# Counting the PSUM seeding matmuls in the group-summed semaphores, with the waits on them renumbered

A Trainium2 kernel in raw Bass, reviewed for correctness before it was run.

## The reference

~~~python
import numpy as np
import jax
import jax.numpy as jnp
def _softmax(x, axis=-1):
    return jax.nn.softmax(x, axis=axis)
def _gelu(x):
    return jax.nn.gelu(x, approximate=True)
def _silu(x):
    return jax.nn.silu(x)
def _sigmoid(x):
    return jax.nn.sigmoid(x)
def _layernorm(x, axis=-1, eps=1e-05):
    m = jnp.mean(x, axis=axis, keepdims=True)
    v = jnp.var(x, axis=axis, keepdims=True)
    return (x - m) / jnp.sqrt(v + eps)
def _scatter_add(tgt, idx, src, axis=0):
    return tgt.at[idx].add(src)
def _segment_sum(src, seg, n):
    return jax.ops.segment_sum(src, seg, n)
kernel_name = 'mk_gnn_resnorm_d2_gnn_r32_482ac2'
def setup_inputs(seed: int=0):
    np.random.seed(seed)
    _w = jnp.asarray
    def _rec_inputs():
        import jax
        import jax.numpy as jnp
        _gk = jax.random.key(seed)
        x = 8.953e-05 + 1 * jax.random.normal(jax.random.fold_in(_gk, 1), (3125, 16), jnp.float32)
        _s = jax.random.randint(jax.random.fold_in(_gk, 2), (50000,), 0, 3125, jnp.int32)
        _d = jax.random.randint(jax.random.fold_in(_gk, 3), (50000,), 0, 3125, jnp.int32)
        _loop = jnp.arange(3125, dtype=jnp.int32)
        src = jnp.concatenate([_s, _d, _loop])
        dst = jnp.concatenate([_d, _s, _loop])
        _o = jnp.argsort(dst, stable=True)
        src = src[_o]
        dst = dst[_o]
        edge_attr_3 = -1.09012e-05 + 0.99985 * jax.random.normal(jax.random.fold_in(_gk, 11), (103125, 3), jnp.float32)
        edge_attr_48 = -3.69585e-06 + 0.999911 * jax.random.normal(jax.random.fold_in(_gk, 12), (103125, 48), jnp.float32)
        edge_type_8 = jax.random.randint(jax.random.fold_in(_gk, 14), (103125,), 0, 8, jnp.int32)
        return (x, src, dst, edge_attr_3, edge_attr_48, edge_type_8)
    x, src, dst, edge_attr_3, edge_attr_48, edge_type_8 = _rec_inputs()
    def _L0_gnn_setup():
        import jax, jax.numpy as jnp
        import numpy as np
        NS, NV = (16, 4)
        EPS = 1e-05
        N_NODES, N_EDGES = (1250, 12500)
        def _bn_scalar(x, g, b):
            m = x.mean(0)
            v = ((x - m) ** 2).mean(0)
            return (x - m) / jnp.sqrt(v + EPS) * g + b
        def _seg_mean(x, idx, n):
            s = jax.ops.segment_sum(x, idx, num_segments=n)
            c = jax.ops.segment_sum(jnp.ones((idx.shape[0],), x.dtype), idx, num_segments=n)
            return s / jnp.maximum(c, 1.0)[:, None]
        def _edge_weights(edge_attr, w1, b1, w2, b2):
            h = jax.nn.relu(edge_attr @ w1 + b1)
            return h @ w2 + b2
        def _forward(node_attr, edge_attr, edge_vec, fc0_w1, fc0_b1, fc0_w2, fc0_b2, fc1_w1, fc1_b1, fc1_w2, fc1_b2, bn0_gs, bn0_bs, bn0_gv, bn1_gs, bn1_bs, edge_index):
            N = node_attr.shape[0]
            E = edge_attr.shape[0]
            src, dst = (edge_index[0], edge_index[1])
            rhat = edge_vec / (jnp.linalg.norm(edge_vec, axis=-1, keepdims=True) + 1e-12)
            sh1 = rhat * float(np.sqrt(3.0))
            w = _edge_weights(edge_attr, fc0_w1, fc0_b1, fc0_w2, fc0_b2)
            wa = w[:, :NS * NS].reshape(E, NS, NS)
            wb = w[:, NS * NS:].reshape(E, NS, NV)
            x = node_attr[dst]
            inv = float(1.0 / np.sqrt(NS))
            msg_s = jnp.einsum('ei,eij->ej', x, wa) * inv
            msg_v = jnp.einsum('ei,eij,ec->ejc', x, wb, sh1) * inv
            msg = jnp.concatenate([msg_s, msg_v.reshape(E, NV * 3)], axis=-1)
            out = _seg_mean(msg, src, N)
            s0 = _bn_scalar(out[:, :NS], bn0_gs, bn0_bs)
            v0 = out[:, NS:].reshape(N, NV, 3)
            vn = jnp.sqrt((v0 ** 2).mean(axis=(0, 2)) + EPS)
            v0 = v0 / vn[None, :, None] * bn0_gv[None, :, None]
            w = _edge_weights(edge_attr, fc1_w1, fc1_b1, fc1_w2, fc1_b2)
            wa = w[:, :NS * NS].reshape(E, NS, NS)
            wb = w[:, NS * NS:].reshape(E, NV, NS)
            s = s0[dst]
            v = v0[dst]
            path_a = jnp.einsum('ei,eij->ej', s, wa)
            path_b = jnp.einsum('eic,ec,eij->ej', v, sh1, wb) * float(1.0 / np.sqrt(3.0))
            msg = (path_a + path_b) * float(1.0 / np.sqrt(NS + NV))
            node1 = _seg_mean(msg, src, N)
            return _bn_scalar(node1, bn1_gs, bn1_bs)
        key = jax.random.key(seed)
        ks = jax.random.split(key, 8)
        d = 3 * NS
        wn = NS * NS + NS * NV
        g = lambda k, shape, sc: jax.random.normal(k, shape, jnp.float32) * sc
        return {'node_attr': g(ks[0], (N_NODES, NS), 1.0), 'edge_attr': g(ks[1], (N_EDGES, d), 1.0), 'edge_vec': g(ks[2], (N_EDGES, 3), 1.0), 'fc0_w1': g(ks[3], (d, d), d ** (-0.5)), 'fc0_b1': jnp.zeros((d,), jnp.float32), 'fc0_w2': g(ks[4], (d, wn), d ** (-0.5)), 'fc0_b2': jnp.zeros((wn,), jnp.float32), 'fc1_w1': g(ks[5], (d, d), d ** (-0.5)), 'fc1_b1': jnp.zeros((d,), jnp.float32), 'fc1_w2': g(ks[6], (d, wn), d ** (-0.5)), 'fc1_b2': jnp.zeros((wn,), jnp.float32), 'bn0_gs': jnp.ones((NS,), jnp.float32), 'bn0_bs': jnp.zeros((NS,), jnp.float32), 'bn0_gv': jnp.ones((NV,), jnp.float32), 'bn1_gs': jnp.ones((NS,), jnp.float32), 'bn1_bs': jnp.zeros((NS,), jnp.float32), 'edge_index': jax.random.randint(ks[7], (2, N_EDGES), 0, N_NODES)}
    _L0_gnn_all = _L0_gnn_setup()
    _L0_gnn_in = {k: v for k, v in _L0_gnn_all.items() if k in ('fc0_w1', 'fc0_b1', 'fc0_w2', 'fc0_b2', 'fc1_w1', 'fc1_b1', 'fc1_w2', 'fc1_b2', 'bn0_gs', 'bn0_bs', 'bn0_gv', 'bn1_gs', 'bn1_bs')}
    del _L0_gnn_all
    def _L1_gnn_setup():
        import jax, jax.numpy as jnp
        import numpy as np
        N_NODES = 3125
        N_EDGES = 100000
        NUM_REL = 8
        def _rgcn_layer(x, src, dst, edge_type, W, root, bias):
            out = x @ root + bias
            x_src = x[src]
            for r in range(W.shape[0]):
                mask = (edge_type == r).astype(x.dtype)
                s = jax.ops.segment_sum(x_src * mask[:, None], dst, num_segments=x.shape[0])
                cnt = jax.ops.segment_sum(mask, dst, num_segments=x.shape[0])
                agg = s / jnp.clip(cnt, 1.0)[:, None]
                out = out + agg @ W[r]
            return out
        key = jax.random.key(seed)
        ks = jax.random.split(key, 9)
        x = jax.random.normal(ks[0], (N_NODES, 16), dtype=jnp.float32)
        edge_index = jax.random.randint(ks[1], (2, N_EDGES), 0, N_NODES, dtype=jnp.int32)
        edge_type = jax.random.randint(ks[2], (N_EDGES,), 0, NUM_REL, dtype=jnp.int32)
        s1 = 1.0 / np.sqrt(16.0)
        s2 = 1.0 / np.sqrt(32.0)
        W1 = jax.random.normal(ks[3], (NUM_REL, 16, 32), dtype=jnp.float32) * s1
        root1 = jax.random.normal(ks[4], (16, 32), dtype=jnp.float32) * s1
        b1 = jnp.zeros((32,), dtype=jnp.float32)
        W2 = jax.random.normal(ks[5], (NUM_REL, 32, 16), dtype=jnp.float32) * s2
        root2 = jax.random.normal(ks[6], (32, 16), dtype=jnp.float32) * s2
        b2 = jnp.zeros((16,), dtype=jnp.float32)
        return {'x': x, 'edge_index': edge_index, 'edge_type': edge_type, 'W1': W1, 'root1': root1, 'b1': b1, 'W2': W2, 'root2': root2, 'b2': b2}
    _L1_gnn_all = _L1_gnn_setup()
    _L1_gnn_in = {k: v for k, v in _L1_gnn_all.items() if k in ('W1', 'root1', 'b1', 'W2', 'root2', 'b2')}
    del _L1_gnn_all
    return {'x': x, 'src': src, 'dst': dst, 'edge_attr_3': edge_attr_3, 'edge_attr_48': edge_attr_48, 'edge_type_8': edge_type_8, 'L0_gnn_fc0_w1': _L0_gnn_in['fc0_w1'], 'L0_gnn_fc0_b1': _L0_gnn_in['fc0_b1'], 'L0_gnn_fc0_w2': _L0_gnn_in['fc0_w2'], 'L0_gnn_fc0_b2': _L0_gnn_in['fc0_b2'], 'L0_gnn_fc1_w1': _L0_gnn_in['fc1_w1'], 'L0_gnn_fc1_b1': _L0_gnn_in['fc1_b1'], 'L0_gnn_fc1_w2': _L0_gnn_in['fc1_w2'], 'L0_gnn_fc1_b2': _L0_gnn_in['fc1_b2'], 'L0_gnn_bn0_gs': _L0_gnn_in['bn0_gs'], 'L0_gnn_bn0_bs': _L0_gnn_in['bn0_bs'], 'L0_gnn_bn0_gv': _L0_gnn_in['bn0_gv'], 'L0_gnn_bn1_gs': _L0_gnn_in['bn1_gs'], 'L0_gnn_bn1_bs': _L0_gnn_in['bn1_bs'], 'L1_gnn_W1': _L1_gnn_in['W1'], 'L1_gnn_root1': _L1_gnn_in['root1'], 'L1_gnn_b1': _L1_gnn_in['b1'], 'L1_gnn_W2': _L1_gnn_in['W2'], 'L1_gnn_root2': _L1_gnn_in['root2'], 'L1_gnn_b2': _L1_gnn_in['b2']}
def reference(x, src, dst, edge_attr_3, edge_attr_48, edge_type_8, L0_gnn_fc0_w1, L0_gnn_fc0_b1, L0_gnn_fc0_w2, L0_gnn_fc0_b2, L0_gnn_fc1_w1, L0_gnn_fc1_b1, L0_gnn_fc1_w2, L0_gnn_fc1_b2, L0_gnn_bn0_gs, L0_gnn_bn0_bs, L0_gnn_bn0_gv, L0_gnn_bn1_gs, L0_gnn_bn1_bs, L1_gnn_W1, L1_gnn_root1, L1_gnn_b1, L1_gnn_W2, L1_gnn_root2, L1_gnn_b2):
    import jax
    import jax.numpy as jnp
    def _L0_gnn_ref(node_attr, edge_attr, edge_vec, fc0_w1, fc0_b1, fc0_w2, fc0_b2, fc1_w1, fc1_b1, fc1_w2, fc1_b2, bn0_gs, bn0_bs, bn0_gv, bn1_gs, bn1_bs, edge_index):
        import jax, jax.numpy as jnp
        import numpy as np
        NS, NV = (16, 4)
        EPS = 1e-05
        N_NODES, N_EDGES = (1250, 12500)
        def _bn_scalar(x, g, b):
            m = x.mean(0)
            v = ((x - m) ** 2).mean(0)
            return (x - m) / jnp.sqrt(v + EPS) * g + b
        def _seg_mean(x, idx, n):
            s = jax.ops.segment_sum(x, idx, num_segments=n)
            c = jax.ops.segment_sum(jnp.ones((idx.shape[0],), x.dtype), idx, num_segments=n)
            return s / jnp.maximum(c, 1.0)[:, None]
        def _edge_weights(edge_attr, w1, b1, w2, b2):
            h = jax.nn.relu(edge_attr @ w1 + b1)
            return h @ w2 + b2
        def _forward(node_attr, edge_attr, edge_vec, fc0_w1, fc0_b1, fc0_w2, fc0_b2, fc1_w1, fc1_b1, fc1_w2, fc1_b2, bn0_gs, bn0_bs, bn0_gv, bn1_gs, bn1_bs, edge_index):
            N = node_attr.shape[0]
            E = edge_attr.shape[0]
            src, dst = (edge_index[0], edge_index[1])
            rhat = edge_vec / (jnp.linalg.norm(edge_vec, axis=-1, keepdims=True) + 1e-12)
            sh1 = rhat * float(np.sqrt(3.0))
            w = _edge_weights(edge_attr, fc0_w1, fc0_b1, fc0_w2, fc0_b2)
            wa = w[:, :NS * NS].reshape(E, NS, NS)
            wb = w[:, NS * NS:].reshape(E, NS, NV)
            x = node_attr[dst]
            inv = float(1.0 / np.sqrt(NS))
            msg_s = jnp.einsum('ei,eij->ej', x, wa) * inv
            msg_v = jnp.einsum('ei,eij,ec->ejc', x, wb, sh1) * inv
            msg = jnp.concatenate([msg_s, msg_v.reshape(E, NV * 3)], axis=-1)
            out = _seg_mean(msg, src, N)
            s0 = _bn_scalar(out[:, :NS], bn0_gs, bn0_bs)
            v0 = out[:, NS:].reshape(N, NV, 3)
            vn = jnp.sqrt((v0 ** 2).mean(axis=(0, 2)) + EPS)
            v0 = v0 / vn[None, :, None] * bn0_gv[None, :, None]
            w = _edge_weights(edge_attr, fc1_w1, fc1_b1, fc1_w2, fc1_b2)
            wa = w[:, :NS * NS].reshape(E, NS, NS)
            wb = w[:, NS * NS:].reshape(E, NV, NS)
            s = s0[dst]
            v = v0[dst]
            path_a = jnp.einsum('ei,eij->ej', s, wa)
            path_b = jnp.einsum('eic,ec,eij->ej', v, sh1, wb) * float(1.0 / np.sqrt(3.0))
            msg = (path_a + path_b) * float(1.0 / np.sqrt(NS + NV))
            node1 = _seg_mean(msg, src, N)
            return _bn_scalar(node1, bn1_gs, bn1_bs)
        return _forward(node_attr, edge_attr, edge_vec, fc0_w1, fc0_b1, fc0_w2, fc0_b2, fc1_w1, fc1_b1, fc1_w2, fc1_b2, bn0_gs, bn0_bs, bn0_gv, bn1_gs, bn1_bs, edge_index)
    def _L1_gnn_ref(x, edge_index, edge_type, W1, root1, b1, W2, root2, b2):
        import jax, jax.numpy as jnp
        import numpy as np
        N_NODES = 3125
        N_EDGES = 100000
        NUM_REL = 8
        def _rgcn_layer(x, src, dst, edge_type, W, root, bias):
            out = x @ root + bias
            x_src = x[src]
            for r in range(W.shape[0]):
                mask = (edge_type == r).astype(x.dtype)
                s = jax.ops.segment_sum(x_src * mask[:, None], dst, num_segments=x.shape[0])
                cnt = jax.ops.segment_sum(mask, dst, num_segments=x.shape[0])
                agg = s / jnp.clip(cnt, 1.0)[:, None]
                out = out + agg @ W[r]
            return out
        src, dst = (edge_index[0], edge_index[1])
        h = _rgcn_layer(x, src, dst, edge_type, W1, root1, b1)
        h = jax.nn.relu(h)
        h = _rgcn_layer(h, src, dst, edge_type, W2, root2, b2)
        return h
    edge_index = jnp.stack([src, dst])
    x = _layernorm(x + _L0_gnn_ref(x, edge_attr_48, edge_attr_3, L0_gnn_fc0_w1, L0_gnn_fc0_b1, L0_gnn_fc0_w2, L0_gnn_fc0_b2, L0_gnn_fc1_w1, L0_gnn_fc1_b1, L0_gnn_fc1_w2, L0_gnn_fc1_b2, L0_gnn_bn0_gs, L0_gnn_bn0_bs, L0_gnn_bn0_gv, L0_gnn_bn1_gs, L0_gnn_bn1_bs, edge_index), axis=-1)
    x = _layernorm(x + _L1_gnn_ref(x, edge_index, edge_type_8, L1_gnn_W1, L1_gnn_root1, L1_gnn_b1, L1_gnn_W2, L1_gnn_root2, L1_gnn_b2), axis=-1)
    return x
_drawn_inputs = setup_inputs
def setup_inputs(seed=0):
    import zlib
    import numpy as np
    out = dict(_drawn_inputs(seed))
    spreads = {'L0_gnn_fc0_b1': (0.0, 0.1),
     'L0_gnn_fc0_b2': (0.0, 0.1),
     'L0_gnn_fc1_b1': (0.0, 0.1),
     'L0_gnn_fc1_b2': (0.0, 0.1),
     'L0_gnn_bn0_gs': (1.0, 0.2),
     'L0_gnn_bn0_bs': (0.0, 0.1),
     'L0_gnn_bn0_gv': (1.0, 0.2),
     'L0_gnn_bn1_gs': (1.0, 0.2),
     'L0_gnn_bn1_bs': (0.0, 0.1),
     'L1_gnn_b1': (0.0, 0.1),
     'L1_gnn_b2': (0.0, 0.36)}
    factors = {}
    for name, (base, spread) in spreads.items():
        noise = np.random.default_rng([zlib.crc32(name.encode()), seed]).standard_normal(out[name].shape)
        drawn = base * np.exp(spread * noise) if base else spread * noise
        out[name] = jnp.asarray(drawn.astype(out[name].dtype))
    for name, factor in factors.items():
        out[name] = (out[name] * factor).astype(out[name].dtype)
    return out
~~~

## The kernel before

This version passed the check below.

Parts that the change does not touch are left out, as marked.

~~~python
import concourse.bass as bass
from concourse import mybir
from contextlib import ExitStack
NODES, EDGES = 3125, 103125
NS, NV, NREL, HID = 16, 4, 8, 32
FD = 3 * NS
EPS = 1e-5
P = 128
TILE_G = 4
GROUP = TILE_G * P
STEPS = -(-EDGES // (2 * GROUP))
GROUPS = 2 * STEPS
TILES = GROUPS * TILE_G
LO4, LO8, LO16 = 784, 392, 196
NPAD = 4 * LO4
CH = 98
C4, C8, C16 = LO4 // CH, LO8 // CH, LO16 // CH
NQ = NPAD // CH
Y1_EACH = 2 * C8
F1 = NS + 3 * NV + 1
M1 = 4 * F1
FT = NS + 3 * NV + NREL
NW1 = (NS + NV) * NS
H1AT = 64
HROWS = FD + 1
PADS = NPAD - NODES
LOW_ACT = 3
# ... lines 28 to 32 left out
def gnn_kernel(nc, x, dst, src, typ, attr, vec, w1, fcb, w2a, w2b, bn0, bn1, rw1, rr1, rb1, rw2, rr2, rb2,
               cst16, cst32, out):
    f32, bf16, f16, i32 = mybir.dt.float32, mybir.dt.bfloat16, mybir.dt.float16, mybir.dt.int32
    ALU, ACT, AX = mybir.AluOpType, mybir.ActivationFunctionType, mybir.AxisListType.X
    ds = bass.ds
    hid_d = nc.dram_tensor("hid_d", (GROUPS, HROWS, GROUP), f32, kind="Internal").ap()
    row_d = nc.dram_tensor("row_d", (NPAD, FT), f32, kind="Internal").ap()
    cidx_d = nc.dram_tensor("cidx_d", (P, TILES), i32, kind="Internal").ap()
    y1_d = nc.dram_tensor("y1_d", (NPAD * NREL, HID), f32, kind="Internal").ap()
    y2_d = nc.dram_tensor("y2_d", (NPAD * NREL, NS), f32, kind="Internal").ap()
    ctx = ExitStack()
    with ctx:
        def sb(name, shape, dt=f32):
            return ctx.enter_context(nc.sbuf_tensor(name, shape, dt))
        def sem(name):
            return ctx.enter_context(nc.semaphore(name))
# ... lines 49 to 55 left out
        rw1_s = sb("rw1_s", [P, 8, NREL * HID])
        rr1_s = sb("rr1_s", [P, 2, 4, HID])
        rw2_s = sb("rw2_s", [P, 4, NREL * NS])
        rr2_s = sb("rr2_s", [P, 2, 8, NS])
        src_i, dst_i, typ_i = sb("src_i", [P, TILES], i32), sb("dst_i", [P, TILES], i32), sb("typ_i", [P, TILES], i32)
        cidx_i = sb("cidx_i", [P, TILES], i32)
# ... lines 62 to 77 left out
        dist = sb("dist", [P, TILE_G * P], bf16)
        ldist = sb("ldist", [P, LOW_ACT, LO8], bf16)
        ddist = sb("ddist", [P, TILE_G, LO16], bf16)
        dlow = [sb(f"dlow{b}", [P, TILE_G, LO16], bf16) for b in range(2)]
        dseg = [sb(f"dseg{b}", [P, TILE_G, P], bf16) for b in range(2)]
        stk = [sb(f"stk{b}", [P, 3, TILE_G * P], bf16) for b in range(2)]
# ... lines 84 to 93 left out
        sq = sb("sq", [P, LO4])
        zeros = sb("zeros", [P, LO8], bf16)
        cdt = sb("cdt", [P, LO16])
        st = sb("st", [P, 8])
        r2 = sb("r2", [CH, NQ, FT])
        xr = sb("xr", [CH, C8, 8 * NS])
        x1 = sb("x1", [CH, C8, 8 * NS])
        x2 = sb("x2", [CH, C8, 8 * NS])
        x1t = sb("x1t", [P, LO8])
        ht = sb("ht", [P, LO4])
        ysb = sb("ysb", [CH, C8 * 8 * NREL * HID])
        lnm, lnv, lnr = sb("lnm", [CH, NQ]), sb("lnv", [CH, NQ]), sb("lnr", [CH, NQ])
        lnd = sb("lnd", [CH, NQ, NS])
        PS = ctx.enter_context(nc.psum_tensor("PS", [P, 8, 512], f32))
        ACC, CNT, HP, WP = 0, 2, 3, 4
# ... lines 109 to 121 left out
        s_stk = [sem(f"stack_ready{n}") for n in range(4)]
        s_scat = [sem(f"group_summed{n}") for n in range(4)]
        s_z, s_u, s_t = sem("z_ready"), sem("u_ready"), sem("relation_weight")
        s_pre, s_sqrt, s_rt = sem("edge_arrays_made"), sem("norm_squared"), sem("norm_rooted")
# ... lines 126 to 132 left out
        HIGH = [(M1, K_H29, s_hi4), (P, K_H16, s_hi8), (P, K_H32, d_hi4), (P, K_H16, d_hi8)]
        LOW = [(s_lo4, LO4), (s_lo8, LO8), (d_lo4, LO4), (d_lo8, LO8)]
        MESSAGE = [F1, NS, HID, NS]
        REDUCTIONS = [5, 1, 1, 1]
# ... lines 137 to 142 left out
        def pipelined(eng, step):
            step(0, 0)
            step(1, 1)
            with eng.Fori(1, STEPS - 1) as i:
                step(2 * i, 0)
                step(2 * i + 1, 1)
            step(GROUPS - 2, 0)
            step(GROUPS - 1, 1)
        def first(g, n=2):
            return isinstance(g, int) and g < n
        def last_group(g):
            return isinstance(g, int) and g == GROUPS - 1
        def turn(g, b):
            return g // 2 + 1 if isinstance(g, int) else (g - b) // 2 + 1
        block = ctx.enter_context(nc.Block())
        @block.sync
        def _(eng):
# ... lines 160 to 166 left out
            def load_late():
# ... lines 168 to 173 left out
                for h in range(8):
                    eng.dma_start(rw1_s[h * NS:(h + 1) * NS, h, :], rw1).then_inc(s_blk, 16)
                    eng.dma_start(rr1_s[h * NS:(h + 1) * NS, h % 2, h // 2, :], rr1).then_inc(s_blk, 16)
                    eng.dma_start(rr2_s[(h // 2) * HID:(h // 2 + 1) * HID, h % 2, h, :], rr2).then_inc(s_blk, 16)
                for h in range(4):
                    eng.dma_start(rw2_s[h * HID:(h + 1) * HID, h, :], rw2).then_inc(s_blk, 16)
# ... lines 180 to 195 left out
            def pass2(g, b):
# ... lines 197 to 200 left out
                eng.dma_start(hid[b][H1AT:H1AT + HROWS, :], hid_d[at, :, :].rearrange("a k n -> k (a n)")).then_inc(s_in[1][b], 16)
            eng.wait_ge(s_w[0], 2 * GROUPS)
            groups(eng, pass2)
            eng.wait_ge(s_pre, 1)
# ... lines 205 to 231 left out
        def _(eng):
# ... lines 233 to 235 left out
            for t in (rw1_s, rw2_s):
                eng.memset(t[:, :, :], 0.0)
            for t in (rr1_s, rr2_s):
                last = eng.memset(t[:, :, :, :], 0.0)
            last.then_inc(s_zero, 1)
# ... lines 241 to 249 left out
            groups(eng, lambda g, b: gather(0, g, b, x, NS, lambda g: eng.wait_ge(s_prod[0], 2 * (g - 1))))
            eng.wait_ge(s_prod[0], 2 * GROUPS)
            eng.wait_ge(s_tab, 16)
            def used2(g):
# ... lines 254 to 256 left out
            groups(eng, lambda g, b: gather(1, g, b, row_d, FT, used2))
            used2(GROUPS + 1)
            eng.wait_ge(s_tab, 16 * (1 + C8))
            groups(eng, lambda g, b: gather(2, g, b, y1_d, HID, lambda g: eng.wait_ge(s_red[2], g - 1)))
            eng.wait_ge(s_red[2], GROUPS)
            eng.wait_ge(s_tab, 16 * (1 + C8 + C4))
            groups(eng, lambda g, b: gather(3, g, b, y2_d, NS, lambda g: eng.wait_ge(s_red[3], g - 1)))
        @block.tensor
        def _(eng):
            mm = nc.tensor.matmul
            eng.wait_ge(s_small, 80)
            def scatter(n, g, b, cols, lo, halves):
                eng.wait_ge(s_stk[n], g + 1)
                for u in range(TILE_G):
                    for part_ in range(3):
                        for half in range(halves):
                            last = mm(PS[0:cols, ACC + half, 0:LO8], stk[b][:, part_, u * cols:(u + 1) * cols],
                                      low[b][:, u, half * LO8:(half + 1) * LO8], start=False, stop=True,
                                      skip_group_check=True)
                    if n == 0:
                        last = mm(PS[:, CNT, 0:LO16], dseg[b][:, u, :], dlow[b][:, u, :], start=False, stop=True,
                                  skip_group_check=True)
                last.then_inc(s_scat[n], 1)
            def make_hidden(g, b):
                eng.wait_ge(s_in[0][b], 16 * turn(g, b))
                if not (isinstance(g, int) and g == 0):
                    eng.wait_ge(s_relu, g)
                mm(PS[0:H1AT + HROWS, HP, :], w1_s[:, :], attr_s[b][:, :], start=True, stop=True).then_inc(s_hid, 1)
            def make_weights(n, g, w2, ready):
                b_ready, b = ready
                b_ready()
                for h in range(2):
                    if not (isinstance(g, int) and g == 0):
                        eng.wait_ge(s_prod[n], 2 * g - 1 + h)
                    for u in range(2):
                        last = mm(PS[:, WP + 2 * h + u, 0:NW1], hid[b][:, (2 * h + u) * P:(2 * h + u + 1) * P],
                                  w2[:, :], start=True, stop=True)
                    last.then_inc(s_w[n], 1)
            def step1(g, b):
                make_weights(0, g, w2a_s, (lambda: eng.wait_ge(s_relu, g + 1), b))
                if not last_group(g):
                    make_hidden(g + 1, 1 - b)
                if not first(g):
                    scatter(0, g - 2, b, M1, LO4, 2)
            eng.wait_ge(s_node, 1)
            for half in range(2):
                mm(PS[:, ACC + half, 0:LO8], zeros[:, 0:P], zeros[:, 0:LO8], start=True, stop=True, skip_group_check=True)
            mm(PS[:, CNT, 0:LO16], zeros[:, 0:P], zeros[:, 0:LO16], start=True, stop=True, skip_group_check=True)
            make_hidden(0, 0)
            pipelined(eng, step1)
            for g in (GROUPS - 2, GROUPS - 1):
                scatter(0, g, g % 2, M1, LO4, 2)
            pe = [0]
            def done(ins):
                pe[0] += 1
                ins.then_inc(s_pe, 1)
            eng.wait_ge(s_late, 80)
            eng.wait_ge(s_node, 3)
            for half in range(2):
                last = mm(PS[0:M1, HP + half, 0:LO8], k(Q_CNT, M1, M1), acc[0:M1, half * LO8:(half + 1) * LO8],
                          start=True, stop=True)
            done(last)
            eng.wait_ge(s_node, NODE_SUM1)
            done(mm(PS[0:M1, 5, 0:1], k(Q_SUM, M1, M1), st[0:M1, 0:1], start=True, stop=True))
            eng.wait_ge(s_node, NODE_SQ1)
            done(mm(PS[0:M1, 6, 0:1], k(Q_SQ, M1, M1), st[0:M1, 2:3], start=True, stop=True))
            for half in range(2):
                last = mm(PS[:, 7, 0:LO8], k(Q_B0 + half * P, P, M1), rec[0:M1, half * LO8:(half + 1) * LO8],
                          start=half == 0, stop=half == 1)
            done(last)
            eng.wait_ge(s_node, NODE_BN1)
            for c in range(C4):
                last = nc.tensor.transpose(PS[0:CH, c // 4, (c % 4) * M1:(c % 4 + 1) * M1],
                                           acc[0:M1, c * CH:(c + 1) * CH], k(Q_ID, M1, M1))
            for c in range(C16):
                last = nc.tensor.transpose(PS[0:CH, 2, c * P:(c + 1) * P], cdt[:, c * CH:(c + 1) * CH], k(Q_ID, P))
            done(last)
            eng.wait_ge(s_node, NODE_ROWS1)
            mm(PS[:, ACC, 0:LO8], zeros[:, 0:P], zeros[:, 0:LO8], start=True, stop=True, skip_group_check=True)
            def step2(g, b):
                make_weights(1, g, w2b_s, (lambda: eng.wait_ge(s_in[1][b], 16 * turn(g, b)), b))
                if not first(g):
                    scatter(1, g - 2, b, P, LO8, 1)
            groups(eng, step2)
            for g in (GROUPS - 2, GROUPS - 1):
                scatter(1, g, g % 2, P, LO8, 1)
            eng.wait_ge(s_node, NODE_SUM2)
            done(mm(PS[:, 5, 0:1], k(Q_S16, P), st[:, 0:1], start=True, stop=True))
            eng.wait_ge(s_node, NODE_SQ2)
            done(mm(PS[:, 6, 0:1], k(Q_S16, P), st[:, 2:3], start=True, stop=True))
            eng.wait_ge(s_node, NODE_BN2)
            for c in range(C8):
                last = nc.tensor.transpose(PS[0:CH, 2, c * P:(c + 1) * P], acc[:, c * CH:(c + 1) * CH], k(Q_ID, P))
            done(last)
            eng.wait_ge(s_node, NODE_X1)
            for c in range(C8):
                last = nc.tensor.transpose(PS[:, 3, c * CH:(c + 1) * CH], x1[:, c, :], k(Q_ID, CH, CH))
            done(last)
            eng.wait_ge(s_node, NODE_X1T)
            eng.wait_ge(s_blk, 16 * 28)
            for half in range(2):
                mm(PS[:, ACC + half, 0:LO8], rr1_s[:, half, :, :].rearrange("p h f -> p (h f)"), x1t[:, :],
                   start=True, stop=True, skip_group_check=True)
            for n in range(4 * C8):
                if n >= 4:
                    eng.wait_ge(s_yact if n % 2 else s_ysb, n // 2 - 1)
                done(mm(PS[0:CH, 4 + n % 4, :], x1t[:, (n // 4) * CH:(n // 4 + 1) * CH],
                        rw1_s[:, 2 * (n % 4):2 * (n % 4) + 2, :].rearrange("p h r -> p (h r)"), start=True, stop=True))
            groups(eng, lambda g, b: scatter(2, g, b, P, LO4, 2))
            eng.wait_ge(s_act, ACT_H)
            for half in range(2):
                mm(PS[:, 2, 0:LO8], rr2_s[:, half, :, :].rearrange("p h f -> p (h f)"),
                   ht[:, half * LO8:(half + 1) * LO8], start=half == 0, stop=half == 1, skip_group_check=True)
            for n in range(C4):
                eng.wait_ge(s_yact if n % 2 else s_ysb, Y1_EACH + n // 2 - 1)
                done(mm(PS[0:CH, 4 + n % 4, :], ht[:, n * CH:(n + 1) * CH], rw2_s[:, :, :].rearrange("p h r -> p (h r)"),
                        start=True, stop=True))
            def scatter4(g, b):
                eng.wait_ge(s_stk[3], g + 1)
                for u in range(TILE_G):
                    for part_ in range(3):
                        last = mm(PS[:, 2, 0:LO8], stk[b][:, part_, u * P:(u + 1) * P], low[b][:, u, 0:LO8],
                                  start=False, stop=True, skip_group_check=True)
                last.then_inc(s_scat[3], 1)
            groups(eng, scatter4)
            eng.wait_ge(s_node, NODE_B2)
            for c in range(C8):
                last = nc.tensor.transpose(PS[0:CH, 3, c * P:(c + 1) * P], acc[:, c * CH:(c + 1) * CH], k(Q_ID, P))
            done(last)
            assert pe[0] == PE_OUT
        @block.scalar
        def _(eng):
            act = nc.scalar.activation
            shf = sh[:, :, :].rearrange("p t c -> p (t c)")
            eng.wait_ge(s_edge, 64)
            act(shf, early[:, 0:3 * TILES], ACT.Square).then_inc(s_rt, 1)
            eng.wait_ge(s_sqrt, 2)
            act(norm[:, :], norm[:, :], ACT.Sqrt).then_inc(s_rt, 1)
            eng.wait_ge(s_small, 80)
            def tile(g, u):
                return ds(g * TILE_G + u, 1) if not isinstance(g, int) else slice(g * TILE_G + u, g * TILE_G + u + 1)
            def distances(n, g):
                cols, kcol, hi = HIGH[n]
                if not first(g, 1):
                    eng.wait_ge(s_mask[n], g)
                eng.sem_inc(s_hold, 1)
                for u in range(TILE_G):
                    last = act(dist[:, u * cols:(u + 1) * cols], k16[:, kcol:kcol + cols], ACT.Abs,
                               bias=hi[:, tile(g, u)], scale=-1.0)
                    if n == 0:
                        last = act(ddist[:, u, :], k16[:, K_IOTA:K_IOTA + LO16], ACT.Abs,
                                   bias=d_lo16[:, tile(g, u)], scale=-1.0)
                    if n == 1 and u < LOW_ACT:
                        last = act(ldist[:, u, :], k16[:, K_IOTA:K_IOTA + LO8], ACT.Abs,
                                   bias=s_lo8[:, tile(g, u)], scale=-1.0)
                last.then_inc(s_dif[n], 1)
            def masks(n, g, b):
                cols = HIGH[n][0]
                if not first(g):
                    eng.wait_ge(s_scat[n], g - 1)
                eng.wait_ge(s_dif[n], g + 1)
                if n == 0:
                    act(dlow[b][:, :, :], ddist[:, :, :], ACT.Relu, bias=1.0, scale=-1.0)
                if n == 1:
                    act(low[b][:, 0:LOW_ACT, 0:LO8], ldist[:, :, :], ACT.Relu, bias=1.0, scale=-1.0)
                act(high[b][:, 0:TILE_G * cols], dist[:, 0:TILE_G * cols], ACT.Relu, bias=1.0, scale=-1.0)\
                    .then_inc(s_mask[n], 1)
            def casts(n, g, b):
                w = TILE_G * MESSAGE[n]
                eng.wait_ge(s_red[n], (g + 1) * REDUCTIONS[n])
                if not first(g, 1):
                    eng.wait_ge(s_stk[n], g)
                act(part[:, 0, 0:w], msg[b][:, 0:w], ACT.Copy).then_inc(s_cast0[n], 1)
                eng.wait_ge(s_sub[n], 2 * g + 1)
                act(part[:, 1, 0:w], rest[:, 0:w], ACT.Copy).then_inc(s_cast1[n], 1)
            def behind(n, g, b):
                if not first(g, 1):
                    casts(n, g - 1, 1 - b)
                    masks(n, g - 1, 1 - b)
            def finish(n):
                casts(n, GROUPS - 1, 1)
                masks(n, GROUPS - 1, 1)
            eng.wait_ge(s_edge_made, 1)
            act(shf, shf, ACT.Copy, scale=3.0 ** 0.5).then_inc(s_rt, 1)
            def rectify(g, b):
# ... lines 442 to 475 left out
            def pass2(g, b):
                behind(1, g, b)
                if not last_group(g):
                    scalars_in(g + 1, 1 - b)
                distances(1, g)
            scalars_in(0, 0)
            eng.wait_ge(s_rest, 1)
            pipelined(eng, pass2)
            finish(1)
            root(P, NODE_VAR2)
            eng.wait_ge(s_node, NODE_LN1)
            act(lnr[:, :], lnv[:, :], ACT.Sqrt).then_inc(s_act, 1)
            y1v = ysb[:, :].rearrange("p (n m) -> p n m", m=512)
            def odd_rows(count, before):
                for n in range(1, count, 2):
                    eng.wait_ge(s_pe, before + n + 1)
                    act(y1v[:, n, :], PS[0:CH, 4 + n % 4, :], ACT.Copy).then_inc(s_yact, 1)
            odd_rows(4 * C8, 9)
            def relational(n):
                def step(g, b):
                    behind(n, g, b)
                    distances(n, g)
                pipelined(eng, step)
                finish(n)
            relational(2)
            eng.wait_ge(s_scat[2], GROUPS)
            for half in range(2):
                last = act(ht[:, half * LO8:(half + 1) * LO8], PS[:, ACC + half, 0:LO8], ACT.Relu, bias=rb1_s[:, 0:1])
            last.then_inc(s_act, 1)
            eng.wait_ge(s_tab, 16 * (1 + C8))
            odd_rows(C4, 9 + 4 * C8)
            relational(3)
            eng.wait_ge(s_node, NODE_LN2)
            act(lnr[:, :], lnv[:, :], ACT.Sqrt).then_inc(s_act, 1)
            eng.wait_ge(s_tab, 16 * (1 + C8 + C4))
        @block.vector
        def _(eng):
            v = nc.vector
            node = [0]
            def link(ins):
                node[0] += 1
                ins.then_inc(s_node, 1)
                eng.wait_ge(s_node, node[0])
            def at(name, value):
                assert node[0] == value, (name, node[0])
            link(v.memset(zeros[:, :], 0.0))
            for b in range(2):
                last = v.memset(msg[b][:, :], 1.0)
            link(last)
            eng.wait_ge(s_edge, 64)
            chain = [0]
# ... lines 527 to 539 left out
            def split8(hi4, lo4, hi8, lo8):
                step(v.tensor_scalar(bit[:, :], lo4[:, :], float(LO8), None, ALU.is_ge))
                step(v.scalar_tensor_tensor(hi8[:, :], hi4[:, :], 2.0, bit[:, :], ALU.mult, ALU.add))
                step(v.scalar_tensor_tensor(lo8[:, :], bit[:, :], -float(LO8), lo4[:, :], ALU.mult, ALU.add))
            split4(src_i, s_hi4, s_lo4)
            eng.wait_ge(s_rt, 2)
# ... lines 546 to 549 left out
            split8(d_hi4, d_lo4, d_hi8, d_lo8)
            step(v.tensor_scalar(bit[:, :], d_lo8[:, :], float(LO16), None, ALU.is_ge))
            step(v.scalar_tensor_tensor(d_lo16[:, :], bit[:, :], -float(LO16), d_lo8[:, :], ALU.mult, ALU.add))
            step(v.scalar_tensor_tensor(d_seg[:, :], d_hi8[:, :], 2.0, bit[:, :], ALU.mult, ALU.add))
            v.scalar_tensor_tensor(d_seg[:, :], d_seg[:, :], float(NREL), typ_f[:, :], ALU.mult, ALU.add)\
             .then_inc(s_edge_made, 1)
            eng.wait_ge(s_edge_made, 1)
            def later_arrays():
                split8(s_hi4, s_lo4, s_hi8, s_lo8)
                v.tensor_tensor(tsel, k16[:, K_IOTA:K_IOTA + NREL].unsqueeze(1).broadcast_to([P, TILES, NREL]),
                                typ_f[:, :].unsqueeze(2).broadcast_to([P, TILES, NREL]), ALU.is_equal)\
                 .then_inc(s_rest, 1)
                step(v.tensor_copy(bit[:, :], src_i[:, :]))
                step(v.scalar_tensor_tensor(bit[:, :], bit[:, :], float(NREL), typ_f[:, :], ALU.mult, ALU.add))
                v.tensor_copy(cidx_i[:, :], bit[:, :]).then_inc(s_pre, 1)
                eng.wait_ge(s_rest, 1)
            eng.wait_ge(s_small, 80)
            eng.wait_ge(s_rt, 3)
            def tile(g, u):
                return ds(g * TILE_G + u, 1) if not isinstance(g, int) else slice(g * TILE_G + u, g * TILE_G + u + 1)
            def tiles(g):
                return ds(g * TILE_G, TILE_G) if not isinstance(g, int) else slice(g * TILE_G, (g + 1) * TILE_G)
            def first_rest(n, g, b):
                w = TILE_G * MESSAGE[n]
                eng.wait_ge(s_cast0[n], g + 1)
                v.tensor_tensor(rest[:, 0:w], msg[b][:, 0:w], part[:, 0, 0:w], ALU.subtract).then_inc(s_sub[n], 1)
            def second_rest(n, g, b):
                w = TILE_G * MESSAGE[n]
                eng.wait_ge(s_cast1[n], g + 1)
                v.tensor_tensor(part[:, 2, 0:w], rest[:, 0:w], part[:, 1, 0:w], ALU.subtract).then_inc(s_sub[n], 1)
                if not first(g):
                    eng.wait_ge(s_scat[n], g - 1)
                lo, width = LOW[n]
                for u in range(TILE_G):
                    if n == 0:
                        v.tensor_scalar(dseg[b][:, u, :], k16[:, K_IOTA:K_IOTA + P], d_seg[:, tile(g, u)], None,
                                        ALU.is_equal)
                    if n != 1 or u >= LOW_ACT:
                        v.tensor_scalar(low[b][:, u, 0:width], k16[:, K_IOTA:K_IOTA + width], lo[:, tile(g, u)], None,
                                        ALU.is_equal)
            def stack(n, g, b):
                f, w = MESSAGE[n], TILE_G * MESSAGE[n]
                a = HIGH[n][0] // f
                eng.wait_ge(s_mask[n], g + 1)
                eng.wait_ge(s_sub[n], 2 * g + 2)
                for m in range(3):
                    last = v.tensor_tensor(
                        stk[b][:, m, 0:w * a].rearrange("p (t h f) -> p t h f", h=a, f=f),
                        high[b][:, 0:w * a].rearrange("p (t h f) -> p t h f", h=a, f=f),
                        part[:, m, 0:w].rearrange("p (t f) -> p t f", f=f).unsqueeze(2).broadcast_to([P, TILE_G, a, f]),
                        ALU.mult)
                last.then_inc(s_stk[n], 1)
            def finish(n):
                first_rest(n, GROUPS - 1, 1)
                second_rest(n, GROUPS - 1, 1)
                stack(n, GROUPS - 1, 1)
            def products(n, g, h, x_in, nj, ni):
                eng.wait_ge(s_w[n], 2 * g + 1 + h)
# ... lines 608 to 611 left out
            def pass1(g, b):
                if not first(g, 1):
                    first_rest(0, g - 1, 1 - b)
                eng.wait_ge(s_gat[0][b], 16 * TILE_G * turn(g, b))
                xg = rows[b][:, 0:TILE_G * NS].rearrange("p (t f) -> p t f", f=NS)
                mv = msg[b][:, 0:TILE_G * F1].rearrange("p (t f) -> p t f", f=F1)
                for h in range(2):
                    products(0, g, h, xg, NS + NV, NS)
                if not first(g, 1):
                    second_rest(0, g - 1, 1 - b)
                for h in range(2):
                    eng.wait_ge(s_prod[0], 2 * g + 1 + h)
                    pv = prod[:, h, :].rearrange("p (t j i) -> p t j i", t=2, j=NS + NV)
                    v.tensor_reduce(tmp4[:, 2 * h:2 * h + 2, :], pv[:, :, NS:NS + NV, :], AX, ALU.add).then_inc(s_red[0], 1)
                    v.tensor_reduce(mv[:, 2 * h:2 * h + 2, 0:NS], pv[:, :, 0:NS, :], AX, ALU.add).then_inc(s_red[0], 1)
                if not first(g, 1):
                    stack(0, g - 1, 1 - b)
                eng.wait_ge(s_red[0], 5 * g + 4)
                v.tensor_tensor(mv[:, :, NS:NS + 3 * NV].rearrange("p t (j c) -> p t j c", c=3),
                                tmp4[:, :, :].unsqueeze(3).broadcast_to([P, TILE_G, NV, 3]),
                                sh[:, tiles(g), :].unsqueeze(2).broadcast_to([P, TILE_G, NV, 3]),
                                ALU.mult).then_inc(s_red[0], 1)
            groups(eng, pass1)
            finish(0)
            at("start", 2)
            eng.wait_ge(s_scat[0], GROUPS)
            link(v.tensor_copy(acc[0:M1, :].rearrange("p (a n) -> p a n", a=2), PS[0:M1, ACC:ACC + 2, 0:LO8]))
            link(v.tensor_scalar(cdt[:, :], PS[:, CNT, 0:LO16], 1.0, None, ALU.max))
            link(v.reciprocal(cdt[:, :], cdt[:, :]))
            eng.wait_ge(s_pe, 1)
            link(v.tensor_scalar(rec[0:M1, :].rearrange("p (a n) -> p a n", a=2), PS[0:M1, HP:HP + 2, 0:LO8], 1.0, None,
                                 ALU.max))
            link(v.reciprocal(rec[0:M1, :], rec[0:M1, :]))
            link(v.scalar_tensor_tensor(acc[0:M1, :], acc[0:M1, :], NS ** -0.5, rec[0:M1, :], ALU.mult, ALU.mult))
            def batch_norm(n, width, bank_sum, pe_sum, pad_col, only, bn, n_act):
                def clear_pads():
                    link(v.tensor_scalar(acc[0:n, width - PADS:width], acc[0:n, width - PADS:width],
                                         k(pad_col, 1, n), None, ALU.mult))
                clear_pads()
                link(v.tensor_reduce(st[0:n, 0:1], acc[0:n, 0:width], AX, ALU.add))
                yield
                eng.wait_ge(s_pe, pe_sum)
                if only is None:
                    link(v.tensor_scalar(st[0:n, 1:2], PS[0:n, 5, 0:1], 1.0 / NODES, None, ALU.mult))
                else:
                    link(v.tensor_scalar(st[0:n, 1:2], PS[0:n, 5, 0:1], k(only, 1, n), 1.0 / NODES, ALU.mult, ALU.mult))
                link(v.tensor_scalar(acc[0:n, 0:width], acc[0:n, 0:width], st[0:n, 1:2], None, ALU.subtract))
                clear_pads()
                link(v.tensor_tensor(sq[0:n, 0:width], acc[0:n, 0:width], acc[0:n, 0:width], ALU.mult))
                link(v.tensor_reduce(st[0:n, 2:3], sq[0:n, 0:width], AX, ALU.add))
                yield
# ... lines 663 to 680 left out
            for c in range(C16):
                link(v.tensor_copy(r2c[:, c], PS[0:CH, 2, c * P:(c + 1) * P].rearrange("p (h f) -> p h f", h=16)))
            link(v.tensor_copy(rec[:, 0:LO8], PS[:, 7, 0:LO8]))
            at("rows1", NODE_ROWS1)
            later_arrays()
# ... lines 686 to 693 left out
                v.tensor_reduce(z[b][:, :, NS:NS + NV], uvec[:, :, :, :], AX, ALU.add).then_inc(s_u, 1)
                eng.wait_ge(s_t, 2 * g + 1)
                v.tensor_reduce(we[:, tiles(g)], tval[:, :, :], AX, ALU.add).then_inc(s_t, 1)
            def pass2(g, b):
                if not first(g, 1):
                    first_rest(1, g - 1, 1 - b)
                eng.wait_ge(s_u, 2 * g + 2)
                eng.wait_ge(s_z, g + 1)
                mv = msg[b][:, 0:TILE_G * NS].rearrange("p (t f) -> p t f", f=NS)
                for h in range(2):
                    products(1, g, h, z[b], NS, NS + NV)
                if not first(g, 1):
                    second_rest(1, g - 1, 1 - b)
                for h in range(2):
                    eng.wait_ge(s_prod[1], 2 * g + 1 + h)
                    pv = prod[:, h, :].rearrange("p (t j i) -> p t j i", t=2, j=NS)
                    last = v.tensor_reduce(mv[:, 2 * h:2 * h + 2, :], pv, AX, ALU.add)
                last.then_inc(s_red[1], 1)
                if not first(g, 1):
                    stack(1, g - 1, 1 - b)
                if not last_group(g):
                    gathered2(g + 1, 1 - b)
            gathered2(0, 0)
            pipelined(eng, pass2)
            finish(1)
            eng.wait_ge(s_scat[1], GROUPS)
            link(v.scalar_tensor_tensor(acc[:, 0:LO8], PS[:, ACC, 0:LO8], (NS + NV) ** -0.5, rec[:, 0:LO8],
                                        ALU.mult, ALU.mult))
            stage = batch_norm(P, LO8, 5, 6, Q_PAD8, None, bn1_s, 2)
            for name, value in (("sum", NODE_SUM2), ("sq", NODE_SQ2), ("var", NODE_VAR2), ("bn", NODE_BN2)):
                next(stage)
                at(name, value)
            def layer_norm(bank, plus, to, n_act):
                d = lnd[:, :, :].rearrange("p q f -> p (q f)")
                link(v.tensor_tensor(to[:, :, :].rearrange("p c n -> p (c n)"), PS[0:CH, bank, :],
                                     plus[:, :, :].rearrange("p c n -> p (c n)"), ALU.add))
                tv = to[:, :, :].rearrange("p c (h f) -> p (c h) f", f=NS)
                wide = [CH, NQ, NS]
                link(v.tensor_reduce(lnm[:, :], tv, AX, ALU.add))
                link(v.tensor_scalar(lnm[:, :], lnm[:, :], 1.0 / NS, None, ALU.mult))
                link(v.tensor_tensor(tv, tv, lnm[:, :].unsqueeze(2).broadcast_to(wide), ALU.subtract))
                link(v.tensor_tensor(lnd[:, :, :], tv, tv, ALU.mult))
                link(v.tensor_reduce(lnv[:, :], lnd[:, :, :], AX, ALU.add))
                link(v.tensor_scalar(lnv[:, :], lnv[:, :], 1.0 / NS, EPS, ALU.mult, ALU.add))
                yield
                eng.wait_ge(s_act, n_act)
                link(v.reciprocal(lnr[:, :], lnr[:, :]))
                link(v.tensor_tensor(tv, tv, lnr[:, :].unsqueeze(2).broadcast_to(wide), ALU.mult))
                yield
            eng.wait_ge(s_pe, 8)
            eng.wait_ge(s_x, 16 * C8)
# ... lines 745 to 749 left out
            eng.wait_ge(s_pe, 9)
            link(v.tensor_copy(x1t[:, :], PS[:, 3, 0:LO8]))
            at("x1t", NODE_X1T)
            y1v = ysb[:, :].rearrange("p (n m) -> p n m", m=512)
            for n in range(0, 4 * C8, 2):
                eng.wait_ge(s_pe, 10 + n)
                v.tensor_copy(y1v[:, n, :], PS[0:CH, 4 + n % 4, :]).then_inc(s_ysb, 1)
            def relational(n):
                f = MESSAGE[n]
                def step(g, b):
                    eng.wait_ge(s_gat[n][b], 16 * TILE_G * turn(g, b))
                    v.tensor_tensor(msg[b][:, 0:TILE_G * f].rearrange("p (t f) -> p t f", f=f),
                                    rows[b][:, 0:TILE_G * f].rearrange("p (t f) -> p t f", f=f),
                                    we[:, tiles(g)].unsqueeze(2).broadcast_to([P, TILE_G, f]), ALU.mult).then_inc(s_red[n], 1)
                    if not first(g, 1):
                        first_rest(n, g - 1, 1 - b)
                        second_rest(n, g - 1, 1 - b)
                        stack(n, g - 1, 1 - b)
                groups(eng, step)
                finish(n)
            relational(2)
            eng.wait_ge(s_tab, 16 * (1 + C8))
            for n in range(0, C4, 2):
                eng.wait_ge(s_pe, 10 + 4 * C8 + n)
                v.tensor_copy(y1v[:, n, :], PS[0:CH, 4 + n % 4, :]).then_inc(s_ysb, 1)
            relational(3)
            eng.wait_ge(s_scat[3], GROUPS)
            link(v.tensor_scalar(acc[:, 0:LO8], PS[:, 2, 0:LO8], rb2_s[:, 0:1], None, ALU.add))
            at("b2", NODE_B2)
            eng.wait_ge(s_pe, PE_OUT)
            stage = layer_norm(3, x1, x2, 5)
            next(stage)
            at("ln2", NODE_LN2)
            next(stage)
            at("out", NODE_OUT)
NODE_SUM1 = 10
NODE_SQ1 = NODE_SUM1 + 5
NODE_VAR1 = NODE_SQ1 + 1
NODE_BN1 = NODE_VAR1 + 3
NODE_ROWS1 = NODE_BN1 + C4 + C16 + 1
NODE_SUM2 = NODE_ROWS1 + 3
NODE_SQ2 = NODE_SUM2 + 5
NODE_VAR2 = NODE_SQ2 + 1
NODE_BN2 = NODE_VAR2 + 3
NODE_LN1 = NODE_BN2 + 7
NODE_X1 = NODE_LN1 + 2
NODE_X1T = NODE_X1 + 1
NODE_B2 = NODE_X1T + 1
NODE_LN2 = NODE_B2 + 7
NODE_OUT = NODE_LN2 + 2
ACT_H = 4
PE_OUT = 9 + 4 * C8 + C4 + 1
def _constants(np):
    row = np.concatenate([np.arange(LO4), np.repeat(np.arange(4), F1), np.repeat(np.arange(4), HID),
                          np.repeat(np.arange(8), NS)])
    c16 = np.ascontiguousarray(np.broadcast_to(row.astype(np.float16), (P, K_END)))
    c32 = np.zeros((P, Q_END), np.float32)
    q, m = np.arange(M1)[:, None], np.arange(M1)[None, :]
    qf, mf = q % F1, m % F1
# ... lines 809 to 821 left out
def kernel(**inputs):
# ... lines 823 to 827 left out
    def edges(v, fill):
        full = np.full((slots,) + v.shape[1:], fill, v.dtype)
        full[:EDGES] = v
        return np.ascontiguousarray(full.reshape((TILES, P) + v.shape[1:]).swapaxes(0, 1))
    x = np.zeros((NPAD, NS), np.float32)
    x[:NODES] = a["x"]
    attr = np.zeros((FD, slots), np.float32)
    attr[:, :EDGES] = a["edge_attr_48"].T
    w1 = np.zeros((FD, H1AT + HROWS), np.float32)
    fcb = np.zeros((H1AT + HROWS, 1), np.float32)
    for n, at in ((0, 0), (1, H1AT)):
        w1[:, at:at + FD] = a[f"L0_gnn_fc{n}_w1"]
        fcb[at:at + FD, 0] = a[f"L0_gnn_fc{n}_b1"]
        fcb[at + FD, 0] = 1
    def weights(n):
# ... lines 843 to 848 left out
        return np.ascontiguousarray(w.transpose(0, 2, 1).reshape(HROWS, NW1))
    bn0 = np.zeros((4, F1, 2), np.float32)
    bn0[:, :NS, 0], bn0[:, :NS, 1] = a["L0_gnn_bn0_gs"], a["L0_gnn_bn0_bs"]
    bn0[:, NS:F1 - 1, 0] = np.repeat(a["L0_gnn_bn0_gv"], 3)
    bn1 = np.tile(np.stack([a["L0_gnn_bn1_gs"], a["L0_gnn_bn1_bs"]], 1), (8, 1))
    c16, c32 = _constants(np)
    arrays = {
# ... lines 856 to 859 left out
        "rr1": a["L1_gnn_root1"], "rb1": np.tile(a["L1_gnn_b1"], 4)[:, None],
        "rw2": np.ascontiguousarray(a["L1_gnn_W2"].transpose(1, 0, 2).reshape(HID, NREL * NS)),
        "rr2": a["L1_gnn_root2"], "rb2": np.tile(a["L1_gnn_b2"], 8)[:, None], "cst16": c16, "cst32": c32,
# ... lines 863 to 865 left out
    args = [nc.dram_tensor(n, v.shape, mybir.dt.from_np(v.dtype), kind="ExternalInput").ap() for n, v in arrays.items()]
    out = nc.dram_tensor("out", (NPAD, NS), mybir.dt.float32, kind="ExternalOutput").ap()
# ... lines 868 to 871 left out
~~~

## The change

Each of the four scatter passes opens its PSUM accumulators with a matmul that uses `start=True`, then adds one group of edges at a time and increments `s_scat[n]` per group. The change makes the opening matmul increment the same semaphore, so the count is one for the seed plus one per finished group. The waits on reuse of the mask and stack buffers become `g` instead of `g - 1`, and the end-of-pass waits become `1 + GROUPS`. A loop's first trip then waits on a real event rather than on zero, and the wait value is the group number itself.

~~~diff
--- before.py
+++ after.py
@@ -300,9 +300,10 @@
                     scatter(0, g - 2, b, M1, LO4, 2)
             eng.wait_ge(s_node, 1)
             for half in range(2):
                 mm(PS[:, ACC + half, 0:LO8], zeros[:, 0:P], zeros[:, 0:LO8], start=True, stop=True, skip_group_check=True)
-            mm(PS[:, CNT, 0:LO16], zeros[:, 0:P], zeros[:, 0:LO16], start=True, stop=True, skip_group_check=True)
+            mm(PS[:, CNT, 0:LO16], zeros[:, 0:P], zeros[:, 0:LO16], start=True, stop=True, skip_group_check=True)\
+                .then_inc(s_scat[0], 1)
             make_hidden(0, 0)
             pipelined(eng, step1)
             for g in (GROUPS - 2, GROUPS - 1):
                 scatter(0, g, g % 2, M1, LO4, 2)
@@ -331,9 +332,10 @@
             for c in range(C16):
                 last = nc.tensor.transpose(PS[0:CH, 2, c * P:(c + 1) * P], cdt[:, c * CH:(c + 1) * CH], k(Q_ID, P))
             done(last)
             eng.wait_ge(s_node, NODE_ROWS1)
-            mm(PS[:, ACC, 0:LO8], zeros[:, 0:P], zeros[:, 0:LO8], start=True, stop=True, skip_group_check=True)
+            mm(PS[:, ACC, 0:LO8], zeros[:, 0:P], zeros[:, 0:LO8], start=True, stop=True, skip_group_check=True)\
+                .then_inc(s_scat[1], 1)
             def step2(g, b):
                 make_weights(1, g, w2b_s, (lambda: eng.wait_ge(s_in[1][b], 16 * turn(g, b)), b))
                 if not first(g):
                     scatter(1, g - 2, b, P, LO8, 1)
@@ -354,20 +356,22 @@
             done(last)
             eng.wait_ge(s_node, NODE_X1T)
             eng.wait_ge(s_blk, 16 * 28)
             for half in range(2):
-                mm(PS[:, ACC + half, 0:LO8], rr1_s[:, half, :, :].rearrange("p h f -> p (h f)"), x1t[:, :],
-                   start=True, stop=True, skip_group_check=True)
+                last = mm(PS[:, ACC + half, 0:LO8], rr1_s[:, half, :, :].rearrange("p h f -> p (h f)"), x1t[:, :],
+                          start=True, stop=True, skip_group_check=True)
+            last.then_inc(s_scat[2], 1)
             for n in range(4 * C8):
                 if n >= 4:
                     eng.wait_ge(s_yact if n % 2 else s_ysb, n // 2 - 1)
                 done(mm(PS[0:CH, 4 + n % 4, :], x1t[:, (n // 4) * CH:(n // 4 + 1) * CH],
                         rw1_s[:, 2 * (n % 4):2 * (n % 4) + 2, :].rearrange("p h r -> p (h r)"), start=True, stop=True))
             groups(eng, lambda g, b: scatter(2, g, b, P, LO4, 2))
             eng.wait_ge(s_act, ACT_H)
             for half in range(2):
-                mm(PS[:, 2, 0:LO8], rr2_s[:, half, :, :].rearrange("p h f -> p (h f)"),
-                   ht[:, half * LO8:(half + 1) * LO8], start=half == 0, stop=half == 1, skip_group_check=True)
+                last = mm(PS[:, 2, 0:LO8], rr2_s[:, half, :, :].rearrange("p h f -> p (h f)"),
+                          ht[:, half * LO8:(half + 1) * LO8], start=half == 0, stop=half == 1, skip_group_check=True)
+            last.then_inc(s_scat[3], 1)
             for n in range(C4):
                 eng.wait_ge(s_yact if n % 2 else s_ysb, Y1_EACH + n // 2 - 1)
                 done(mm(PS[0:CH, 4 + n % 4, :], ht[:, n * CH:(n + 1) * CH], rw2_s[:, :, :].rearrange("p h r -> p (h r)"),
                         start=True, stop=True))
@@ -412,9 +416,9 @@
                 last.then_inc(s_dif[n], 1)
             def masks(n, g, b):
                 cols = HIGH[n][0]
                 if not first(g):
-                    eng.wait_ge(s_scat[n], g - 1)
+                    eng.wait_ge(s_scat[n], g)
                 eng.wait_ge(s_dif[n], g + 1)
                 if n == 0:
                     act(dlow[b][:, :, :], ddist[:, :, :], ACT.Relu, bias=1.0, scale=-1.0)
                 if n == 1:
@@ -497,9 +501,9 @@
                     distances(n, g)
                 pipelined(eng, step)
                 finish(n)
             relational(2)
-            eng.wait_ge(s_scat[2], GROUPS)
+            eng.wait_ge(s_scat[2], 1 + GROUPS)
             for half in range(2):
                 last = act(ht[:, half * LO8:(half + 1) * LO8], PS[:, ACC + half, 0:LO8], ACT.Relu, bias=rb1_s[:, 0:1])
             last.then_inc(s_act, 1)
             eng.wait_ge(s_tab, 16 * (1 + C8))
@@ -577,9 +581,9 @@
                 w = TILE_G * MESSAGE[n]
                 eng.wait_ge(s_cast1[n], g + 1)
                 v.tensor_tensor(part[:, 2, 0:w], rest[:, 0:w], part[:, 1, 0:w], ALU.subtract).then_inc(s_sub[n], 1)
                 if not first(g):
-                    eng.wait_ge(s_scat[n], g - 1)
+                    eng.wait_ge(s_scat[n], g)
                 lo, width = LOW[n]
                 for u in range(TILE_G):
                     if n == 0:
                         v.tensor_scalar(dseg[b][:, u, :], k16[:, K_IOTA:K_IOTA + P], d_seg[:, tile(g, u)], None,
@@ -633,9 +637,9 @@
                                 ALU.mult).then_inc(s_red[0], 1)
             groups(eng, pass1)
             finish(0)
             at("start", 2)
-            eng.wait_ge(s_scat[0], GROUPS)
+            eng.wait_ge(s_scat[0], 1 + GROUPS)
             link(v.tensor_copy(acc[0:M1, :].rearrange("p (a n) -> p a n", a=2), PS[0:M1, ACC:ACC + 2, 0:LO8]))
             link(v.tensor_scalar(cdt[:, :], PS[:, CNT, 0:LO16], 1.0, None, ALU.max))
             link(v.reciprocal(cdt[:, :], cdt[:, :]))
             eng.wait_ge(s_pe, 1)
@@ -715,9 +719,9 @@
                     gathered2(g + 1, 1 - b)
             gathered2(0, 0)
             pipelined(eng, pass2)
             finish(1)
-            eng.wait_ge(s_scat[1], GROUPS)
+            eng.wait_ge(s_scat[1], 1 + GROUPS)
             link(v.scalar_tensor_tensor(acc[:, 0:LO8], PS[:, ACC, 0:LO8], (NS + NV) ** -0.5, rec[:, 0:LO8],
                                         ALU.mult, ALU.mult))
             stage = batch_norm(P, LO8, 5, 6, Q_PAD8, None, bn1_s, 2)
             for name, value in (("sum", NODE_SUM2), ("sq", NODE_SQ2), ("var", NODE_VAR2), ("bn", NODE_BN2)):
@@ -772,9 +776,9 @@
             for n in range(0, C4, 2):
                 eng.wait_ge(s_pe, 10 + 4 * C8 + n)
                 v.tensor_copy(y1v[:, n, :], PS[0:CH, 4 + n % 4, :]).then_inc(s_ysb, 1)
             relational(3)
-            eng.wait_ge(s_scat[3], GROUPS)
+            eng.wait_ge(s_scat[3], 1 + GROUPS)
             link(v.tensor_scalar(acc[:, 0:LO8], PS[:, 2, 0:LO8], rb2_s[:, 0:1], None, ALU.add))
             at("b2", NODE_B2)
             eng.wait_ge(s_pe, PE_OUT)
             stage = layer_norm(3, x1, x2, 5)
~~~

## The check

The check is the build for the chip, then a run in the instruction-level simulator with its race detector on. The run must end, and the outputs must be finite and agree with the reference within bounds. The ways it can end:

A. it passes
B. a data race: two accesses to the same memory (SBUF, PSUM or DRAM) that nothing orders, a PSUM bank conflict among them
C. a semaphore race: a wait that different increments can meet, or an increment or clear that is not ordered with a wait and can change what the wait sees
D. deadlock or hang: instructions wait on each other for ever, whether the build finds the cycle, the simulator stops, or the run times out
E. NaN or inf turns up in an output or on the way
F. wrong values: finite, but they differ from the reference by more than the check allows
G. a read of memory that was never written or still holds another tile's data, or an access out of bounds
H. the build refuses the kernel: no space, an operand or instruction that the hardware rules do not allow, or a check of the builder such as low-precision accumulation
I. the chip stops the program with an error

## The review, before the run

**Totals.** `STEPS` is ceil(103125 / 1024) = 101, so `GROUPS` is 202.
- Pass 0: `step1` calls `scatter(0, g - 2, ...)` for g = 2..201, which is 200 increments. The tail loop adds 2 and the CNT seed 1, giving 203.
- Pass 1: the same 200 + 2, plus the single seed after `NODE_ROWS1`, giving 203.
- Passes 2 and 3: 202 scatters through `groups`, plus one `last.then_inc` after the two-half seed loop, giving 203 each.

All four final waits read `1 + GROUPS` = 203: Vector for n = 0, 1, 3 and Scalar for n = 2. None is short and none is out of reach.

**Buffer reuse.** Group g writes `low[b]`, `high[b]`, `dlow[b]`, `dseg[b]` and `stk[b]`, last read by the scatter of group g-2. By then the count must be the seed plus groups 0..g-2, which is 1 + (g-1) = g. Both `masks` and `second_rest` wait for exactly `g`. `stack` inherits the order through `second_rest`, which precedes it on Vector. At the end, `finish` uses g = 201: the seed plus groups 0..199 makes 201.

**The place that deserves the least trust: trip one of the loops.** `first(g)` holds only for Python ints. In `pipelined`, the trip i = 1 calls `behind(n, 2*i, 0)`, which calls `masks` with the symbolic group 2*i-1 = 1. The old wait was for 0 and always passed; the new one is for 1, so group 1 now truly waits for the seed. The same holds for `second_rest(n, g - 1, ...)`. This is the one new dependency, so each seed must not depend on masks or stacks of its own pass.
- n = 0: the seed waits only for `s_small` and `s_node` ≥ 1, which is Vector's first memset. It precedes `make_hidden(0, 0)`. No cycle.
- n = 1: the seed waits for `NODE_ROWS1`. Vector reaches that before `later_arrays()`, `gathered2(0, 0)` and pass 2. Scalar's part in the first batch norm is also before its pass 2. No cycle.
- n = 2: the seed waits for `NODE_X1T` and the 28 `s_blk` loads, then precedes the y1 matmuls. Both Scalar (`odd_rows`) and Vector drain those before `relational(2)`, so the seed is already done.
- n = 3: the seed waits for `s_act` ≥ `ACT_H`, which Scalar gives after `ht`. It precedes the y2 matmuls, which both engines drain before `relational(3)`. No cycle.

**Semaphore order.** Every increment of `s_scat[n]` shown comes from a matmul on the tensor queue. The Trainium skill, "TensorE: Matmul & The Clock Gate", states that matmuls start and finish in program order. The v-th increment therefore has one possible source, and no other engine can meet a wait. In passes 0, 2 and 3 the increment sits on the last seeding matmul, so it covers all banks.

**Across passes.** Pass 1 reuses `low` and `stk` after Vector's wait on `s_scat[0]`, now 203, which still means all 202 groups. Pass 3 on Scalar follows the 203 wait on `s_scat[2]`. Vector's pass 3 still follows through `s_tab` and `s_pe`.

**PSUM.** The seed's operands, `start` flags and banks are unchanged: ACC 0/1 and CNT 2, or bank 2 in pass 3. The scatters still use `start=False` over columns the seed has set. The readers of these banks still follow the last scatter.

**Build.** Each seed instruction carries one update, as the other matmuls do; fp32 matmuls with an update already exist through `done(mm(...))`. The expression `g` as a wait value is already used for `s_mask` and `s_stk`. Rebinding `last` is harmless because each use follows its own assignment.

**Numerics and reads.** No data operand changes.

**Remaining doubt.** An unshifted wait on `s_scat` in the omitted lines would be one group too weak and would race. The visible uses are consistent: two reuse waits and four final waits are all shifted. The omitted parts include loads, stores, gathers, `rectify`, `root` and `scalars_in`, whose natural waits are on other semaphores.

A 93%, B 2%, C 1%, D 2%, E 0.3%, F 0.7%, G 0.3%, H 0.5%, I 0.2%.

Forecast: A

## The result

The version passed the check.

## Which parts matter

Each of these was run through the same check:

- the change without its part at lines 304 to 304 (from `mm(PS[:, CNT, 0:LO16], zeros[:, 0:P], zeros[:, 0:LO16], start=True, st`) of the kernel before: deadlocked ("DeadlockException: Deadlock detected! / simulate(): machine quiescent with 45 timeline(s) still parked — deadlock: /   core 0 I-1551: parked on SemWait { wait: SyncWait { sync_type: semaphore, id: 169, ant_name: Some("node_step"), wait_mode: sem_ge_imm, wait_value: Some(16), wait_reg: None }, receive_overhead_ns: 8 }")
- the change without its part at lines 335 to 359 (from `mm(PS[:, ACC, 0:LO8], zeros[:, 0:P], zeros[:, 0:LO8], start=True, stop`) of the kernel before: deadlocked ("DeadlockException: Deadlock detected! / simulate(): machine quiescent with 42 timeline(s) still parked — deadlock: /   core 0 I-1040: parked on DeviceAcquire { device: Engine { engine: PE, component: WAIT_STAGE }, role: OTHER, parts: DeviceParts { mask: 65535, mode: 0 } }")
- the change without its part at lines 368 to 416 (from `mm(PS[:, 2, 0:LO8], rr2_s[:, half, :, :].rearrange("p h f -> p (h f)")`) of the kernel before: failed with a data race ("RaceCondition: Single-core race (core 0) / WRITE(dlow0) without proper synchronization with prior op READ(dlow0) which is PE instruction #26, but this WRITE is only synchronized with PE instructions through #19. / Prior Instruction I-703 :  PE Matmult out=[dt.float32@PS_set+1024:[[4096, 128], [1, 196]]] in=[dt.bfloat16@dlow0_set:[[784, 128], [1, 196]], dt.bfloat16@dseg0_set:[[512, 128], [1, 128]]] start_tensor_calc=False stop_tensor_calc=True tile_size=(128, 128) tile_position=(0, 0) ")

## Why

**The count.** `GROUPS` is 202. Each pass now raises `s_scat[n]` once for its opening matmul and once per scattered group, so it ends at 203. All four end-of-pass waits read `1 + GROUPS`, which is 203. After groups 0..g-2 the count is 1 + (g-1) = g, and `masks` and `second_rest` wait for exactly that before group g overwrites buffers that group g-2 used.

**The reuse wait in `masks`.** The run without the part at lines 368 to 416 keeps the old `eng.wait_ge(s_scat[n], g - 1)` there, while pass 0's seed still increments. It fails with a data race on `dlow0`, and the printed PE numbers can be counted out, one per matmul from 1:
- The three seeds are 1 to 3, and `make_hidden(0, 0)` is 4.
- `step1` of group 0 has four weight matmuls and one hidden matmul, 5 to 9.
- Group 1 takes 10 to 14.
- Group 2 takes 15 to 18 and its `make_hidden` of group 3 is 19.
- `scatter(0, 0, ...)` follows: six ACC matmuls, 20 to 25, and then 26, the CNT matmul that reads `dlow[0]`.

So the unordered read is the first read of `dlow0` by group 0's scatter. The write that matches is the one by `masks` for group 2. Its old wait, for 1, is met by the seed alone. With `g`, it needs 2, the seed plus group 0's scatter, whose increment sits on its last matmul. An ordering through #19 fits a link by way of `make_hidden`; the lines that would show it are left out.

**The seed increment of pass 0.** Without the part at line 304, `s_scat[0]` can reach only 202. In code order, Vector meets `eng.wait_ge(s_scat[0], 1 + GROUPS)` when only 2 links have been made. Every later step of `s_node` comes after that wait. Tensor's remaining work after the scatters waits for `s_node` ≥ 3, and it holds no further increment of `s_scat[0]`. Nothing can satisfy Vector. The printed waiter, on `node_step` for 16, fits this: 16 is `NODE_VAR1`, beyond that wait. Nothing shown makes the reuse waits block in this variant. They become one group stricter, so group g waits for scatter g-1, which needs the stack of group g-1 but not group g's masks; the order of `rectify` and `masks` on Scalar is in lines left out.

**The seeds of passes 1 and 2.** The run without lines 335 to 359 drops both increments and deadlocks. By count, pass 1 already stops it: `s_scat[1]` ends at 202 against Vector's 203. The printed line names only a PE timeline held at the wait stage, so it does not itself identify the waiter. Pass 2's increment is not tested separately by this run.

**No new cycle.** In the symbolic first trip, group 1 now waits for 1 instead of 0, and so for the seed. The seed of pass 0 needs only the `zeros` memset and the small loads. The seed of pass 1 needs `NODE_ROWS1`, which Vector reaches before its pass 2. The seeds of passes 2 and 3 come before the table matmuls that both engines evacuate before `relational(n)`. The passing run confirms that no cycle arises.

**What is not settled.** The missing `s_scat[3]` increment was removed together with the `masks` part, and the race came first; by count Vector's last wait would then hang (not run). An unshifted wait in `second_rest` would leave `low` exposed in passes 2 and 3. In passes 0 and 1 the wait on `s_w[n]` in `products` comes first and is met by a matmul issued after that scatter, so there the exposure, of `low` and in pass 0 of `dseg`, is left to `finish` (not run). An end wait left at `GROUPS` would let the reader of the accumulators start before the last scatter (not run).

## On a chip

Nothing shown was run on a chip. The Trainium skill's "PSUM — Partial Sum Buffer" says that an increment attached to the producing matmul fires on its completion and that matmuls complete in issue order, so the counting should carry over. The PSUM flags and banks are the same as before the change, which leaves any chip question about them where it was.

## The review in hindsight

The forecast was right. The deciding step was the paragraph on buffer reuse, "1 + (g-1) = g", together with the totals of 203. The runs with parts left out confirm both: an old `g - 1` in `masks` races on `dlow0`, and a missing seed increment in pass 0 deadlocks. The check of each seed for a dependence on masks or stacks of its own pass covered the one new dependency, that of group 1 on the seed.

There is one real slip. The review lists `high[b]` among the buffers "last read by the scatter of group g-2". `scatter` reads `stk`, `low`, `dseg` and `dlow`; `high` is read by Vector's `stack`. The conclusion survives, because `scatter` waits for `s_stk[n]`, which `stack` raises on its last product, so the count of scatters implies that `high` has been read. That extra link should have been named.

## What to carry to other kernels

When an extra increment is added to a semaphore ahead of all the counted ones and in order with them, list every wait on it and shift each by the same amount. A reuse wait left unshifted became one group too weak and raced here, and an increment left out under a shifted end wait hung the kernel. Count both the total and the value at the first reuse. In a symbolic first trip, also check that the new event does not depend on work that the waiting engine does after that wait.
